# A change to a kernel

A Trainium2 kernel in raw Bass. Each change is traced through the code before it is run; then its result is given, and at the end why.

## The inputs

From the reference program:

~~~python
kernel_name = 'mk_gnn_resnorm_d4_gnn_r8_24d7ff'
~~~

The reference program's inputs, by name, type and shape:

~~~text
x: float32 [512, 512]
src: int32 [16384]
dst: int32 [16384]
edge_attr_4: float32 [16384, 4]
edge_attr_8: float32 [16384, 8]
L0_gnn_W: float32 [8, 64, 512]
L0_gnn_a: float32 [8, 128]
L1_gnn_Wq: float32 [512, 2048]
L1_gnn_bq: float32 [2048]
L1_gnn_Wk: float32 [512, 2048]
L1_gnn_bk: float32 [2048]
L1_gnn_Wv: float32 [512, 2048]
L1_gnn_bv: float32 [2048]
L1_gnn_Wskip: float32 [512, 2048]
L1_gnn_bskip: float32 [2048]
L1_gnn_Wlin: float32 [2048, 512]
L1_gnn_blin: float32 [512]
L1_gnn_gamma: float32 [512]
L1_gnn_beta: float32 [512]
L2_gnn_W_up0: float32 [128, 128]
L2_gnn_W_up1: float32 [128, 128]
L2_gnn_W_mlp1: float32 [8, 64]
L2_gnn_W_mlp2: float32 [64, 64]
L2_gnn_W_mlp3: float32 [64, 64]
L2_gnn_W_mlp4: float32 [64, 512]
L2_gnn_W_out0: float32 [256, 128]
L2_gnn_W_out1: float32 [256, 128]
L3_gnn_W1: float32 [512, 1024]
L3_gnn_att_src1: float32 [4, 256]
L3_gnn_att_dst1: float32 [4, 256]
L3_gnn_b1: float32 [1024]
L3_gnn_W2: float32 [1024, 1024]
L3_gnn_att_src2: float32 [4, 256]
L3_gnn_att_dst2: float32 [4, 256]
L3_gnn_b2: float32 [1024]
L3_gnn_fcW: float32 [1024, 512]
L3_gnn_fcb: float32 [512]
~~~

## The kernel

This version passes the check below. Parts that the changes do not touch are left out, as marked.

~~~python
from contextlib import ExitStack
import concourse.bass as bass
from concourse import mybir
F32 = mybir.dt.float32
F32R = mybir.dt.float32r
BF16 = mybir.dt.bfloat16
F16 = mybir.dt.float16
I32 = mybir.dt.int32
U32 = mybir.dt.uint32
ALU = mybir.AluOpType
ACT = mybir.ActivationFunctionType
AX = mybir.AxisListType
P = 128
N = 512
D = 512
E = 16384
NB = N // P
KB = D // P
ET = E // P
# ... lines 20 to 28 stand in the diff
EPS = 1e-5
H0, F0 = 8, 64
H1 = 4
H3, F3 = 4, 256
W3 = H3 * F3
MUL = 128
HID = 64
SILU_2MOM = 1.679177
GROUP = 8
SPLIT_PASSES = ((0, 0), (0, 1), (1, 0))
class Steps:
    def __init__(self, eng, sem, turn=0, per_turn=0):
        self.eng, self.sem, self.base, self.n, self.per_turn = eng, sem, turn * per_turn, 0, per_turn
    def link(self, instruction):
        self.mark(instruction)
        self.wait()
    def mark(self, instruction):
        instruction.then_inc(self.sem, 1)
        self.n += 1
    def wait(self):
        self.eng.wait_ge(self.sem, self.base + self.n)
    def done(self):
        assert self.n == self.per_turn, self.n
def graph_kernel(nc, x, src, dst, ea, ef, w0, a0, wq, bq, wk, bk, wv, bv, wskip, bskip, wlin, blin, gamma, beta,
# ... lines 53 to 55 left out
    with ctx:
        def sem(name):
            return ctx.enter_context(nc.semaphore(name))
        def sb(name, shape, dt=F32, where=ctx):
            return where.enter_context(nc.sbuf_tensor(name, shape, dt))
        ps = [ctx.enter_context(nc.psum_tensor(f"bank{b}", [P, 512], F32)) for b in range(8)]
        records = nc.dram_tensor("records", [NU * UNIT, REC], F32)
        xup_dram = nc.dram_tensor("xup_dram", [N, 4 * MUL], F32)
        ident = sb("ident", [P, P])
        ones = sb("ones", [P, P])
        iota = sb("iota", [P, N])
        xs = sb("xs", [P, NB, D])
        xT = sb("xT", [P, KB, N])
        count = sb("count", [P, NB, N])
        nomask = sb("nomask", [P, NB, N])
        ln_stat = sb("ln_stat", [P, NB, 6])
# ... lines 72 to 78 stand in the diff
        gamma_b = sb("gamma_b", [P, D])
        s_xbeta, s_xlast, s_h1v = sem("s_xbeta"), sem("s_xlast"), sem("s_h1v")
        s_gate_dve, s_gate_pool, s_gate_sp = sem("s_gate_dve"), sem("s_gate_pool"), sem("s_gate_sp")
        def psum4(b):
            return ps[b][:, :].rearrange("p (c n) -> p c n", c=4)
        def variances(dve, s, s_var):
# ... lines 85 to 88 left out
            dve.tensor_scalar(ln_std[:, :], ln_mv[:, :, 1], EPS, None, ALU.add).then_inc(s_var, 1)
# ... lines 90 to 94 left out
        def layernorm(dve, s, s_var, s_std, src_t, dst_t, s_done):
# ... lines 96 to 98 left out
            for c in range(NB):
                dve.tensor_scalar(dst_t[:, c, :], src_t[:, c, :], ln_mv[:, c, 0:1], ln_r[:, c:c + 1],
                                  ALU.subtract, ALU.mult).then_inc(s_done, 1)
        lay1 = ExitStack()
        wA, wB, wC = ([sb(f"w{n}{part}", [P, KB, D], F32R, lay1) for part in ("_hi", "_lo")] for n in "ABC")
# ... lines 104 to 107 left out
        s_bTp, s_bT = sem("s_bTp"), sem("s_bT")
# ... lines 109 to 120 left out
        def split_weights(pool, i, job, high_done=False):
            half, turn = job % 2, i * (3 - job % 2) + job // 2
            w = split_buffer(job)
            pool.wait_ge(s_stage[half], turn * 16 + 16)
            pool.sem_inc(s_gate_pool, 1)
            if not high_done:
                pool.tensor_scalar(w[0][:, :, :], stage[:, half, :, :], 1.0, 1.0, ALU.mult, ALU.mult).then_inc(s_wh, 1)
# ... lines 128 to 131 left out
        with ExitStack() as c0:
            def t0(name, shape, dt=F32):
                return sb(name, shape, dt, c0)
            iota_i = t0("iota_i", [P, N], I32)
            iota_h = t0("iota_h", [P, N], F16)
            tri = t0("tri", [P, P])
            fill = t0("fill", [P, NU * UNIT // P, REC])
            dst_i, src_i, tmp_i = (t0(n, [P, ET], I32) for n in ("dst_i", "src_i", "tmp_i"))
            dst_f, src_f, blk_f, loc_f, pos_f = (t0(n, [P, ET]) for n in ("dst_f", "src_f", "blk_f", "loc_f", "pos_f"))
            pos_i = t0("pos_i", [P, ET], I32)
# ... lines 142 to 148 stand in the diff
            zero_b = t0("zero_b", [P, N], BF16)
            ohd = t0("ohd", [P, 4, N], BF16)
            ohs = t0("ohs", [P, 4, N], BF16)
            w0_sb = t0("w0_sb", [P, KB, D])
            w0T = t0("w0T", [P, KB, D])
# ... lines 154 to 158 left out
            diag = t0("diag", [P, NB, P])
            tsum = t0("tsum", [P, 2, N])
            esc = t0("esc", [P, 2, N])
            lsc = t0("lsc", [P, 2, N])
# ... lines 163 to 169 stand in the diff
            exT = w0T[:, 2:4, :].rearrange("p b (g n) -> p b g n", g=NB)
            y0 = fill[:, :, :].rearrange("p r k -> p (r k)")[:, 0:NB * D].rearrange("p (c d) -> p c d", c=NB)
            s_idx, s_att, s_x, s_w0, s_a0, s_fill = (sem(n) for n in ("s_idx", "s_att", "s_x", "s_w0", "s_a0", "s_fill"))
            s_const, s_ident, s_iota, s_tot, s_off = (sem(n) for n in ("s_const", "s_ident", "s_iota", "s_tot", "s_off"))
            s_loc, s_pos, s_rec = (sem(n) for n in ("s_loc", "s_pos", "s_rec"))
            s_sent = [sem(f"s_sent{b}") for b in range(2)]
            s_fillset, s_oh, s_ohfree, s_cnt, s_cs, s_sij, s_efhi = (
                sem(n) for n in ("s_fillset", "s_oh", "s_ohfree", "s_cnt", "s_cs", "s_sij", "s_efhi"))
            s_t0, s_t0c, s_xh, s_xhc, s_zero = (sem(n) for n in ("s_t0", "s_t0c", "s_xh", "s_xhc", "s_zero"))
            s_mT, s_mTc = sem("s_mT"), sem("s_mTc")
            s_v0, s_diag, s_sjb, s_ts, s_em, s_ex = (sem(n) for n in ("s_v0", "s_diag", "s_sjb", "s_ts", "s_em", "s_ex"))
            s_nm, s_xT, s_xTc, s_o, s_y, s_lm, s_ri = (sem(n) for n in ("s_nm", "s_xT", "s_xTc", "s_o", "s_y", "s_lm", "s_ri"))
            s_ln0, s_ln0r, s_lnx0, s_xT0, s_xT0c = (sem(n) for n in ("s_ln0", "s_ln0r", "s_lnx0", "s_xT0", "s_xT0c"))
            with nc.Block() as block:
                @block.sync
                def _(sp):
# ... lines 186 to 196 left out
                    sp.dma_start(records.ap().rearrange("(p r) k -> p r k", p=P), fill[:, :, :]).then_inc(s_fill, 16)
# ... lines 198 to 207 left out
                def _(pool):
                    pool.iota(iota_i[:, :], pattern=[[1, N]], base=0, channel_multiplier=0).then_inc(s_iota, 1)
                    pool.memset(ones[:, :], 1.0).then_inc(s_const, 1)
                    pool.memset(ident[:, :], 0.0).then_inc(s_const, 1)
# ... lines 212 to 221 left out
                    pool.tensor_copy(rec[:, :, R_SRC].bitcast(I32), src_i[:, :]).then_inc(s_rec, 1)
                    pool.wait_ge(s_att, 32)
                    pool.tensor_copy(rec[:, :, R_Y:R_SRC], ea_sb[:, :, :]).then_inc(s_rec, 1)
# ... lines 225 to 231 left out
                    def send(tile):
                        group = tile // GROUP
                        b, turn = group % 2, group // 2
# ... lines 235 to 245 left out
                def _(pe):
# ... lines 247 to 262 left out
                    for c in range(NB):
                        pe.matmul(ps[4 + c][:, :], zero_b[:, 0:P], zero_b[:, :], start=True, stop=False,
                                  skip_group_check=True)
# ... lines 266 to 285 left out
                    for c in range(NB):
                        mm = pe.matmul(ps[4 + c][:, :], zero_b[:, 0:P], zero_b[:, :], start=False, stop=True,
                                       skip_group_check=True)
# ... lines 289 to 294 left out
                    def turn(h, c):
# ... lines 296 to 339 left out
                def _(act):
# ... lines 341 to 361 left out
                    def tsum_step(h, c):
                        act.wait_ge(s_sjb, h + 1)
                        act.wait_ge(s_em, h * 4 + c + 1)
                        act.activation(tsum[:, c % 2, :], ps[0][:, :], ACT.Identity,
                                       bias=sij[:, 1, c, bass.ds(h, 1)]).then_inc(s_ts, 1)
# ... lines 367 to 370 left out
                    def evac_step(h, c):
                        act.wait_ge(s_xT, h * 4 + c + 1)
                        act.wait_ge(s_o, h * 4 + c + 1)
                        act.activation(exT[:, c % 2, :, :].rearrange("p g n -> p (g n)"), ps[2 + c % 2][:, :],
                                       ACT.Copy).then_inc(s_xTc, 1)
# ... lines 376 to 394 left out
                    act.activation(bT[:, :, :].rearrange("p a b -> p (a b)"), ps[6][:, 0:48], ACT.Copy).then_inc(s_bT, 1)
                    root(act, s_ln0, s_ln0r)
                @block.vector
                def _(dve):
# ... lines 399 to 412 left out
                    s.link(dve.tensor_tensor(mask_g[:, :, :], blk_f[:, None, :].to_broadcast([P, NG, ET]),
                                             iota[:, 0:NG, None].to_broadcast([P, NG, ET]), ALU.is_equal))
                    for g in range(NG):
                        s.mark(dve.tensor_tensor_scan(scan_g[:, g, :], ones[:, :], mask_g[:, g, :], 0.0,
                                                      ALU.mult, ALU.add))
# ... lines 418 to 437 stand in the diff
                        dve.wait_ge(s_ohfree, tile + 1)
                        dve.tensor_scalar(ohd[:, k, :], iota_h[:, :], dst_f[:, bass.ds(tile, 1)], None, ALU.is_equal)
                        dve.tensor_scalar(ohs[:, k, :], iota_h[:, :], src_f[:, bass.ds(tile, 1)], None,
                                          ALU.is_equal).then_inc(s_oh, 1)
                    with dve.Fori(0, ET // 16 + 1) as i:
# ... lines 443 to 458 left out
                    with dve.Fori(0, NB) as c:
                        for k in range(ET // 8):
                            one_hots(c * (ET // 8) + (ET // 2 + k), k % 4)
                            if k % 4 == 3:
                                step = k // 4
# ... lines 464 to 477 left out
                    dve.tensor_tensor(diag[:, :, :], ident[:, None, :].to_broadcast([P, NB, P]),
                                      sij[:, 0, :, 0:1].to_broadcast([P, NB, P]), ALU.mult).then_inc(s_diag, 1)
# ... lines 480 to 489 left out
                    def diagonal(h):
                        dve.wait_ge(s_ts, h * 4 + 1)
                        dve.tensor_tensor(diag[:, :, :], ident[:, None, :].to_broadcast([P, NB, P]),
                                          sij[:, 0, :, bass.ds(h, 1)].to_broadcast([P, NB, P]), ALU.mult).then_inc(s_diag, 1)
# ... lines 494 to 517 left out
                    def head(h, first=False, last=False):
                        for c in range(NB):
                            ahead = (h, c + 1) if c < NB - 1 else (h + 1, 0)
# ... lines 521 to 544 left out
        with ExitStack() as c1:
# ... lines 546 to 567 left out
            with nc.Block() as block:
# ... lines 569 to 597 left out
                def _(pe):
# ... lines 599 to 607 left out
                    def product(bank, left, lcols, right, start=True, stop=True, wait_last=None):
                        for k in range(KB):
                            if k == KB - 1 and wait_last:
                                wait_last()
                            for n, (a, b) in enumerate(SPLIT_PASSES):
                                mm = pe.matmul(bank, left[a][:, k, lcols], right[b][:, k, :],
                                               start=(start and k == 0 and n == 0),
                                               stop=(stop and k == KB - 1 and n == len(SPLIT_PASSES) - 1),
                                               skip_group_check=True)
# ... lines 617 to 703 left out
                def _(dve):
# ... lines 705 to 715 left out
                    with dve.Fori(0, H1) as i:
# ... lines 717 to 753 left out
                        def v_low(c):
                            dve.wait_ge(s_hi, i * 20 + HV + c + 1)
                            dve.tensor_tensor(q_or_v[1][:, c, :], vt1[:, c % 2, :], q_or_v[0][:, c, :].bitcast(F32),
                                              ALU.subtract).then_inc(s_vlo, 1)
                        for c in range(NB):
# ... lines 759 to 763 left out
                            dve.tensor_tensor(vt1[:, c % 2, :], ps[4 + c][:, :], bvb[:, bass.ds(h, 1), :].rearrange("p a c -> p (a c)"),
                                              ALU.add).then_inc(s_vt, 1)
# ... lines 766 to 769 left out
                        for c in range(NB):
                            dve.wait_ge(s_hi, i * 20 + HT + c + 1)
                            dve.tensor_tensor(k_or_p[1][:, :, c * P:(c + 1) * P], psum4(4 + c),
                                              k_or_p[0][:, :, c * P:(c + 1) * P].bitcast(F32), ALU.subtract).then_inc(s_free, 1)
# ... lines 774 to 785 left out
        b3row = sb("b3row", [W3 // P, 2, P], F32, lay3)
        s_w3 = [sem(f"s_w3_{n}") for n in range(3)]
        s_b3 = sem("s_b3")
        with ExitStack() as c2:
            def t2(name, shape, dt=F32):
                return sb(name, shape, dt, c2)
            wup = t2("wup", [P, 2, MUL])
            EFR = 2 * (R_Y - R_EF)
            EFP = 2 * EFR
            UT = UNIT // P
# ... lines 796 to 801 stand in the diff
            lows = t2("lows", [EFP, 1])
            wmB = t2("wmB", [P, P])
            wmC = t2("wmC", [P, 2, P])
            wm4_sb = t2("wm4_sb", [P, 4 * MUL])
# ... lines 806 to 812 stand in the diff
            hB = t2("hB", [P, UNIT])
            hC = t2("hC", [P, UNIT])
            upper = t2("upper", [P, 1])
# ... lines 816 to 822 stand in the diff
            sg = shared[:, 0:PT * 4 * MUL].rearrange("p (i d) -> p i d", i=PT)
            mT = shared[:, 0:8 * N].rearrange("p (c h n) -> p c h n", c=4, h=2)
            mT4 = shared[:, 8 * N:9 * N]
            y2 = acc[:, 0:NB * D].rearrange("p (c d) -> p c d", c=NB)
            s_w2, s_uT, s_uTc, s_up, s_upc, s_xup = (sem(n) for n in ("s_w2", "s_uT", "s_uTc", "s_up", "s_upc", "s_xup"))
            s_rl = [sem(f"s_rl{b}") for b in range(2)]
            s_ra = [sem(f"s_ra{b}") for b in range(2)]
            s_sg = [sem(f"s_sg{i}") for i in range(PT)]
            s_h3, s_oh2, s_ohy = (sem(n) for n in ("s_h3", "s_oh2", "s_ohy"))
            s_m, s_mc, s_w, s_msg, s_sc, s_fl, s_d2 = (sem(n) for n in ("s_m", "s_mc", "s_w", "s_msg", "s_sc", "s_fl", "s_d2"))
            s_mT2, s_mT2a, s_mT2v, s_o2 = (sem(n) for n in ("s_mT2", "s_mT2a", "s_mT2v", "s_o2"))
            s_x2, s_x3in, s_wm, s_upd, s_upper, s_lows = (
# ... lines 835 to 855 stand in the diff
                        u = group // 2 % 2
                        sp.dma_start(wmA[group * 8:(group + 1) * 8, u * HID:(u + 1) * HID], wm1).then_inc(s_wm, 16)
                    for u in range(2):
                        rows = slice(u * HID, (u + 1) * HID)
                        sp.dma_start(wmB[rows, rows], wm2).then_inc(s_wm, 16)
                        for half in range(2):
                            sp.dma_start(wmC[rows, u, half * HID:(half + 1) * HID], wm3).then_inc(s_wm, 16)
                    load_input(1, 1)
# ... lines 864 to 869 left out
                    def loads(p, b):
                        sp.wait_ge(s_m, (p - 2) * STEPS + 1)
                        sp.sem_inc(s_gate_sp, 1)
                        load_input(p, b)
                        sp.wait_ge(s_sc, (p - 2) * PT + PT + 2)
                        sp.sem_inc(s_gate_sp, 1)
                        load_records(p, b)
# ... lines 877 to 887 left out
                    LOADS = PAIRS // 2 - 1
                    assert LOADS >= W3 // P >= KB and PAIRS == 2 * (LOADS + 1)
                    with sp.Fori(0, KB) as j:
                        loads(j * 2 + 2, 0)
                        weights3(w31_sb, w31, j, s_w3[0])
                        loads(j * 2 + 3, 1)
                        weights3(w32_sb, w32, j, s_w3[1])
                        weights3(fcw_sb, fcw, j, s_w3[2])
                    with sp.Fori(KB, W3 // P) as j:
                        loads(j * 2 + 2, 0)
# ... lines 898 to 906 stand in the diff
                        if i == 0:
                            pool.wait_ge(s_rl[b], turn * 32 + 32)
                            pool.sem_inc(s_gate_pool, 1)
                        u, k = divmod(i, UT)
# ... lines 911 to 913 left out
                    def low_h3(p, b, u):
                        pool.wait_ge(s_mc, p * COPIES + (5, 7)[u])
                        pool.tensor_tensor(h3[:, b, u, :], hC[:, :], h3[:, b, u, :].bitcast(F32), ALU.subtract)\
                            .then_inc(s_h3, 1)
                    def pair(p, turn, b):
                        for i in range(PT):
                            pool.wait_ge(s_msg, p * PT + i + 1)
                            pool.sem_inc(s_gate_pool, 1)
                            gather(turn, 1 - b, i)
                            if i == 5:
                                low_h3(p + 1, 1 - b, 0)
                            if i == 7:
                                low_h3(p + 1, 1 - b, 1)
                    pool.memset(wmA[:, :], 0.0).then_inc(s_lows, 1)
                    pool.memset(wmB[:, :], 0.0).then_inc(s_lows, 1)
                    pool.memset(wmC[:, :, :], 0.0).then_inc(s_lows, 1)
                    pool.wait_ge(s_lows, 3)
                    pool.wait_ge(s_upper, 4)
                    pool.wait_ge(s_wm, 16 * 14)
                    pool.tensor_scalar(wmA_t[:, :], wmA[:, :], lows[:, :], 1.0, ALU.mult, ALU.mult).then_inc(s_lows, 1)
                    pool.wait_ge(s_lows, 4)
                    pool.tensor_tensor(wmA_s[:, :], wmA[:, :], wmA_t[:, :].bitcast(F32), ALU.subtract).then_inc(s_lows, 1)
                    pool.memset(acc[:, :], 0.0).then_inc(s_lows, 1)
                    low_h3(0, 0, 0)
                    low_h3(0, 0, 1)
                    pool.wait_ge(s_xup, 16 * NB)
                    for i in range(PT):
                        gather(0, 0, i)
                    pair(0, 0, 0)
# ... lines 943 to 945 left out
                    for i in range(PT):
                        pool.wait_ge(s_sg[i], 16 * PAIRS)
                def turn_features(pe):
                    for c in range(NB):
                        pe.wait_ge(s_x2, c + 1)
                        for m in range(4):
                            part = xs[:, c, 0:MUL] if m == 0 else xs[:, c, MUL + m - 1:D:3]
# ... lines 953 to 963 left out
                def _(pe):
                    def edge_mlp(p, turn, b, step):
                        if step == 0:
                            pe.wait_ge(s_ra[b], turn * 64 + 64)
                            if not isinstance(turn, int) or p > 0:
# ... lines 969 to 1020 stand in the diff
                    edge_mlp(0, 0, 0, 1)
                    turn_features(pe)
                    edge_mlp(0, 0, 0, 2)
                    up_features(pe)
# ... lines 1025 to 1039 stand in the diff
                        for j in range(4 if n < 8 else NG):
                            if n < 8:
                                c, g = n // 2, (n % 2) * 4 + j
                                mm = pe.transpose(ps[4 + n % 4][:, j * P:(j + 1) * P],
                                                  acc[:, g * ACC_W + c * MUL:g * ACC_W + (c + 1) * MUL], ident[:, :])
# ... lines 1045 to 1050 left out
                    for c in range(NB):
                        nodes = slice(c * P, (c + 1) * P)
                        for m in range(4):
# ... lines 1054 to 1057 left out
                            for n, (t, half) in enumerate(terms):
                                mm = pe.matmul(ps[c][:, m * MUL:(m + 1) * MUL], t, wout[:, min(m, 1), half, :],
                                               start=(n == 0), stop=(n == len(terms) - 1))
                        mm.then_inc(s_o2, 1)
                @block.scalar
# ... lines 1063 to 1071 stand in the diff
                            act.activation((hA, hB)[step - 1][:, :], src_ps[:, :], ACT.Silu,
                                           scale=(8 ** -0.5, SILU_2MOM * HID ** -0.5)[step - 1]).then_inc(s_mc, 1)
                        else:
                            u = step - 3
                            if u or not isinstance(p, int) or p > 0:
                                act.wait_ge(s_h3, p * 2 + u)
                            act.activation(hC[:, :], src_ps[:, :], ACT.Silu, scale=SILU_2MOM * HID ** -0.5).then_inc(s_mc, 1)
                            act.wait_ge(s_mc, p * COPIES + (4, 6)[u])
                            act.activation(h3[:, b, u, :], hC[:, :], ACT.Copy, scale=upper[:, :]).then_inc(s_mc, 1)
                    def rows(p, b, i):
# ... lines 1082 to 1084 left out
                        if not isinstance(p, int) or p * PT + i >= OHB:
                            act.wait_ge(s_sc, p * PT + i - OHB + 1 + 2)
                        for m in range(4):
                            ins = act.activation(ohy[:, i % OHB, m, :], oh[:, u, k, :], ACT.Copy,
                                                 scale=rb[:, b, u, k, R_Y + m:R_Y + m + 1])
                        ins.then_inc(s_ohy, 1)
                    def pair(p, b, more=True):
                        for i in range(PT):
                            if i + 2 < PT:
                                rows(p, b, i + 2)
                            elif more:
                                rows(p + 1, 1 - b, i + 2 - PT)
                            if more and i in STEP_AT:
                                edge_mlp(p + 1, 1 - b, STEP_AT[i])
                    root(act, s_ln1a, s_ln1ar)
                    act.wait_ge(s_upper, 4)
                    edge_mlp(0, 0, 0)
                    root(act, s_ln1b, s_ln1br)
                    edge_mlp(0, 0, 1)
                    act.wait_ge(s_uT, 1)
                    for m in (0, 1):
                        act.activation(uT[:, m, :], ps[m][:, :], ACT.Copy).then_inc(s_uTc, 1)
                    edge_mlp(0, 0, 2)
                    for c in (0, 2):
                        act.wait_ge(s_up, c + 1)
                        act.activation(xup[:, c, :], ps[c][:, :], ACT.Copy, scale=MUL ** -0.5).then_inc(s_upc, 1)
# ... lines 1111 to 1119 left out
                    for n in range(0, 9, 2):
# ... lines 1121 to 1125 left out
                        else:
                            act.activation(mT4, ps[4 + n % 4][:, :], ACT.Copy).then_inc(s_mT2a, 1)
                    root(act, s_ln2, s_ln2r)
                @block.vector
                def _(dve):
                    dve.memset(upper[0:HID, :], 0.0).then_inc(s_upper, 1)
                    dve.memset(upper[HID:P, :], 1.0).then_inc(s_upper, 1)
                    dve.memset(lows[0:EFR, :], 0.0).then_inc(s_upper, 1)
                    dve.memset(lows[EFR:EFP, :], 1.0).then_inc(s_upper, 1)
                    h1 = uT
                    s = Steps(dve, s_h1v, 1, NB)
                    variances(dve, s, s_ln1a)
                    for c in range(NB):
                        s.mark(dve.scalar_tensor_tensor(h1[:, c, :], ps[c][:, :], ln_mv[:, c, 0:1], gamma_b[:, :],
                                                        ALU.subtract, ALU.mult))
                    dve.wait_ge(s_ln1ar, 1)
# ... lines 1142 to 1157 left out
                    dve.tensor_tensor(wm4_s[1][:, :], wm4_sb[:, :], wm4_s[0][:, :].bitcast(F32), ALU.subtract).then_inc(s_w4, 1)
# ... lines 1159 to 1161 left out
                    for c in (1, 3):
                        dve.wait_ge(s_up, c + 1)
                        dve.tensor_scalar(xup[:, c, :], ps[c][:, :], MUL ** -0.5, None, ALU.mult).then_inc(s_upd, 1)
                    dve.wait_ge(s_lows, 6)
                    def one_hots(p, turn, b, u):
                        if u == 0:
                            dve.wait_ge(s_rl[b], turn * 32 + 32)
                        if not isinstance(p, int) or p > 0:
                            dve.wait_ge(s_ohy, (p * 2 + u - 1) * UT)
                            dve.sem_inc(s_gate_dve, 1)
                        dve.tensor_tensor(oh[:, u, :, :], iota[:, None, 0:GW].to_broadcast([P, UT, GW]),
# ... lines 1173 to 1215 stand in the diff
                                        ps[4 + n % 4][:, :].rearrange("p (j h n) -> p h j n", j=4, h=2)).then_inc(s_mT2v, 1)
                    for c in range(NB):
                        dve.wait_ge(s_o2, c + 1)
                        sc2 = 1.0 / (16.0 * 10.0)
                        s.mark(dve.scalar_tensor_tensor(y2[:, c, 0:MUL], ps[c][:, 0:MUL], sc2, xs[:, c, 0:MUL], ALU.mult, ALU.add))
                        dve.scalar_tensor_tensor(y2[:, c, MUL:].rearrange("p (v m) -> p m v", m=3),
                                                 ps[c][:, MUL:].rearrange("p (m v) -> p m v", m=3), sc2,
                                                 xs[:, c, MUL:].rearrange("p (v m) -> p m v", m=3),
                                                 ALU.mult, ALU.add).then_inc(s_o2c, 1)
                        s.wait()
                        dve.wait_ge(s_o2c, c + 1)
# ... lines 1227 to 1229 left out
        with ExitStack() as c3:
# ... lines 1231 to 1246 left out
            s_att3, s_b3p, s_b3T, s_loops, s_y3, s_out = (sem(n) for n in ("s_att3", "s_b3p", "s_b3T", "s_loops", "s_y3", "s_out"))
            s_ln3, s_ln3r, s_x3, s_x3c, s_v3 = (sem(n) for n in ("s_ln3", "s_ln3r", "s_x3", "s_x3c", "s_v3"))
            q = {n: sem(f"s3_{n}") for n in ("hp", "hc", "dg", "bc", "t", "l", "e", "nm", "c", "n", "p", "pc", "g", "oc",
                                             "v", "m", "d")}
            NH = 2 * NB
            def conv_tensor(pe, j, w_sb, kc, in_T):
# ... lines 1253 to 1271 left out
                def turn(t, c):
# ... lines 1273 to 1303 left out
            def conv_scalar(act, j, out_T):
# ... lines 1305 to 1323 left out
                def output(t, c):
                    act.wait_ge(q["g"], t * 4 + c + 3)
                    for f in range(FB):
                        row = (t - j * H3) * FB + f
                        ins = act.activation(out_T[:, bass.ds(row, 1), c * P:(c + 1) * P].rearrange("p a n -> p (a n)"),
# ... lines 1329 to 1495 left out
~~~

## The check

Each version is built for the chip and then run in the instruction-level simulator with its race detector on. The run must end, and the outputs must be finite and agree with the reference within bounds. A version can fail by a data race, a semaphore race, a deadlock, NaN or inf, wrong values, a read of memory that it has not written, or a refusal by the build. The simulator fills memory that was never written with NaN and refuses most reads of bytes that still belong to an earlier tile.

## Change 1, to the kernel above

~~~diff
--- before.py
+++ after.py
@@ -20,9 +20,11 @@
 UNIT = 4 * P
 GW = 64
 NG = N // GW
-NU = E // UNIT + NG
+FUNIT = 2 * P
+NF = E // FUNIT + NG
+NU = NF * FUNIT // UNIT
 PAIRS = NU // 2
-assert NU == 2 * PAIRS
+assert NU == 2 * PAIRS and NF * FUNIT == NU * UNIT
 ACC_W = 640
 R_EF, R_LO, R_Y, R_SRC, R_DST, REC = 0, 8, 16, 20, 21, 24
 NEG = -1.0e30
@@ -72,7 +74,7 @@
         ln_mv = sb("ln_mv", [P, NB, 2])
         ln_std = sb("ln_std", [P, NB])
         ln_r = sb("ln_r", [P, NB])
-        ubase = sb("ubase", [P, NU], I32)
+        ubase = sb("ubase", [P, NF], I32)
         s_stage = [sem(f"s_stage{b}") for b in range(2)]
         s_wh, s_split = sem("s_wh"), sem("s_split")
         s_b1 = sem("s_load_bias1")
@@ -142,7 +144,7 @@
             tot = t0("tot", [P, NG])
             sc = t0("sc", [P, 6, NG])
             sc_i = t0("sc_i", [P, 2, NG], I32)
-            ub_f = t0("ub_f", [P, NU])
+            ub_f = t0("ub_f", [P, NF])
             ef_sb = t0("ef_sb", [P, ET, 8])
             ea_sb = t0("ea_sb", [P, ET, 4])
             rec = t0("rec", [P, ET, REC])
@@ -163,7 +165,7 @@
             emx = t0("emx", [P, 2])
             nmx = t0("nmx", [P, 4])
             mask_g, scan_g = (t[:, :, :].rearrange("p j n -> p (j n)").rearrange("p (g t) -> p g t", g=NG) for t in (prod, esc))
-            ub_c = lsc[:, :, :].rearrange("p j n -> p (j n)")[:, 0:NU * NG].rearrange("p (u g) -> p u g", u=NU)
+            ub_c = lsc[:, :, :].rearrange("p j n -> p (j n)")[:, 0:NF * NG].rearrange("p (u g) -> p u g", u=NF)
             ex = w0T[:, 0:2, :]
             rsum = t0("rsum", [P, 4])
             rinv = t0("rinv", [P, 4])
@@ -418,20 +420,20 @@
                     s.wait()
                     dve.tensor_copy(tot[:, :], scan_g[:, :, ET - 1]).then_inc(s_tot, 1)
                     dve.wait_ge(s_off, 1)
-                    s.link(dve.tensor_scalar(sc_i[:, 0, :], ps[2][:, NG:2 * NG], float(UNIT - 1), None, ALU.add))
-                    s.link(dve.tensor_scalar(sc_i[:, 1, :], sc_i[:, 0, :], 9, None, ALU.logical_shift_right))
+                    s.link(dve.tensor_scalar(sc_i[:, 0, :], ps[2][:, NG:2 * NG], float(FUNIT - 1), None, ALU.add))
+                    s.link(dve.tensor_scalar(sc_i[:, 1, :], sc_i[:, 0, :], 8, None, ALU.logical_shift_right))
                     s.link(dve.tensor_copy(sc[:, 0, :], sc_i[:, 1, :]))
                     s.link(dve.tensor_tensor_scan(sc[:, 1, :], ones[:, 0:NG], sc[:, 0, :], 0.0, ALU.mult, ALU.add))
                     s.link(dve.tensor_tensor(sc[:, 2, :], sc[:, 1, :], sc[:, 0, :], ALU.subtract))
-                    s.link(dve.tensor_scalar(sc[:, 3, :], sc[:, 2, :], float(UNIT), -1.0, ALU.mult, ALU.add))
+                    s.link(dve.tensor_scalar(sc[:, 3, :], sc[:, 2, :], float(FUNIT), -1.0, ALU.mult, ALU.add))
                     s.link(dve.tensor_tensor(sc[:, 4, :], ps[2][:, 0:NG], sc[:, 3, :], ALU.add))
                     s.link(dve.tensor_tensor(scan_g[:, :, :], scan_g[:, :, :],
                                              sc[:, 4, :, None].to_broadcast([P, NG, ET]), ALU.add))
                     s.link(dve.tensor_tensor(scan_g[:, :, :], scan_g[:, :, :], mask_g[:, :, :], ALU.mult))
                     s.link(dve.tensor_reduce(pos_f[:, :], scan_g[:, :, :].rearrange("p g t -> p t g"), AX.X, ALU.add))
                     dve.tensor_copy(pos_i[:, :], pos_f[:, :]).then_inc(s_pos, 1)
-                    s.link(dve.tensor_tensor(ub_c[:, :, :], iota[:, 0:NU, None].to_broadcast([P, NU, NG]),
-                                             sc[:, 2, None, :].to_broadcast([P, NU, NG]), ALU.is_ge))
+                    s.link(dve.tensor_tensor(ub_c[:, :, :], iota[:, 0:NF, None].to_broadcast([P, NF, NG]),
+                                             sc[:, 2, None, :].to_broadcast([P, NF, NG]), ALU.is_ge))
                     s.link(dve.tensor_reduce(ub_f[:, :], ub_c[:, :, :], AX.X, ALU.add))
                     s.link(dve.tensor_scalar(ubase[:, :], ub_f[:, :], float(ACC_W), -float(ACC_W), ALU.mult, ALU.add))
                     def one_hots(tile, k):
@@ -796,6 +798,9 @@
             PT = 2 * UT
             NBLK = 8
             OHB = 4
+            MSGB = 4
+            FT = FUNIT // P
+            MLP_BANK, EXTRA_BANK = 3, 2
             wmA = t2("wmA", [EFP, P])
             wmA_t = t2("wmA_t", [EFP, P], F32R)
             wmA_s = t2("wmA_s", [EFP, P], F32R)
@@ -806,7 +811,7 @@
             wm4_s = [t2(f"wm4{part}", [P, 4 * MUL], F32R) for part in ("_hi", "_lo")]
             wout = t2("wout", [P, 2, 2, MUL])
             rb = t2("rb", [P, 2, 2, UT, REC])
-            ra = t2("ra", [P, 2, UT, 2, 2, R_Y - R_EF])
+            ra = t2("ra", [P, 2, UT, 2, R_Y - R_EF])
             shared = t2("shared", [P, 9 * N])
             efT = t2("efT", [EFP, UNIT], F32R)
             hA = t2("hA", [P, UNIT])
@@ -816,7 +821,7 @@
             h3 = t2("h3", [P, 2, 2, UNIT], F32R)
             oh = t2("oh", [P, 2, UT, GW])
             ohy = t2("ohy", [P, OHB, 4, GW])
-            msg = t2("msg", [P, 2, NBLK, MUL])
+            msg = t2("msg", [P, MSGB, NBLK, MUL])
             acc = t2("acc", [P, NG * ACC_W])
             uT = shared[:, 0:4 * N].rearrange("p (m n) -> p m n", m=4)
             xup = shared[:, 4 * N:8 * N].rearrange("p (c d) -> p c d", c=NB)
@@ -835,21 +840,23 @@
                 sem(n) for n in ("s_x2", "s_x3in", "s_wm", "s_upd", "s_upper", "s_lows"))
             s_ln1a, s_ln1ar, s_ln1b, s_ln1br, s_ln2, s_ln2r = (
                 sem(n) for n in ("s_ln1a", "s_ln1ar", "s_ln1b", "s_ln1br", "s_ln2", "s_ln2r"))
-            s_w4, s_gate_pe, s_o2c = (sem(n) for n in ("s_w4", "s_gate_pe", "s_o2c"))
+            s_w4, s_gate_pe, s_o2c, s_flx = (sem(n) for n in ("s_w4", "s_gate_pe", "s_o2c", "s_flx"))
             STEPS, COPIES = 5, 7
-            STEP_AT = {0: 0, 1: 1, 3: 2, 4: 3, 6: 4}
+            STEP_AT = {0: 0, 1: 1, 2: 2, 4: 3, 6: 4}
             with nc.Block() as block:
                 @block.sync
                 def _(sp):
                     def edges(u):
-                        return records.ap()[bass.ds(u * UNIT, UNIT), :].rearrange("(p t) k -> p t k", p=P)
+                        return records.ap()[bass.ds(u * UNIT, UNIT), :].rearrange("(h p t) k -> p h t k", h=UNIT // FUNIT, p=P)
                     def load_input(p, b):
                         for u in range(2):
-                            for copy in range(2):
-                                sp.dma_start(ra[:, b, :, copy, u, :], edges(p * 2 + u)[:, :, R_EF:R_Y]).then_inc(s_ra[b], 16)
+                            for h in range(UNIT // FUNIT):
+                                sp.dma_start(ra[:, b, h * FT:(h + 1) * FT, u, :], edges(p * 2 + u)[:, h, :, R_EF:R_Y])\
+                                    .then_inc(s_ra[b], 16)
                     def load_records(p, b):
                         for u in range(2):
-                            sp.dma_start(rb[:, b, u, :, :], edges(p * 2 + u)).then_inc(s_rl[b], 16)
+                            sp.dma_start(rb[:, b, u, :, :].rearrange("p (h t) k -> p h t k", h=UNIT // FUNIT), edges(p * 2 + u))\
+                                .then_inc(s_rl[b], 16)
                     load_input(0, 0)
                     sp.wait_ge(s_lows, 3)
                     for group in range(8):
@@ -898,9 +905,7 @@
                         weights3(w32_sb, w32, j, s_w3[1])
                         loads(j * 2 + 3, 1)
                         weights3(fcw_sb, fcw, j, s_w3[2])
-                    with sp.Fori(W3 // P, LOADS) as j:
-                        loads(j * 2 + 2, 0)
-                        loads(j * 2 + 3, 1)
+                    assert LOADS == W3 // P
                 @block.gpsimd
                 def _(pool):
                     def gather(turn, b, i):
@@ -969,52 +974,57 @@
                                 pe.wait_ge(s_mc, p * COPIES - 1)
                             pe.sem_inc(s_gate_pe, 1)
                             for k in range(UT):
-                                mm = pe.transpose(ps[6][0:EFP, k * P:(k + 1) * P],
-                                                  ra[:, b, k, :, :, :].rearrange("p a u k -> p (a u k)"), ident[:, :])
+                                mm = pe.transpose(ps[MLP_BANK][0:EFP, k * P:(k + 1) * P],
+                                                  ra[:, b, k, None, :, :].to_broadcast([P, 2, 2, R_Y - R_EF]), ident[:, :])
                         else:
-                            pe.wait_ge(s_mc, p * COPIES + min(step, 3))
+                            pe.wait_ge(s_mc, p * COPIES + step)
                             pe.sem_inc(s_gate_pe, 1)
                             w, t = ((wmA_s[:, :], efT), (wmB[:, :], hA), (wmC[:, 0, :], hB), (wmC[:, 1, :], hB))[step - 1]
-                            mm = pe.matmul(ps[6 + step % 2][:, :], w, t[:, :], start=True, stop=True)
+                            mm = pe.matmul(ps[MLP_BANK][:, :], w, t[:, :], start=True, stop=True)
                         mm.then_inc(s_m, 1)
                     def weights(p, b, i):
                         u, k = divmod(i, UT)
                         if k == 0:
                             pe.wait_ge(s_h3, p * 2 + u + 1)
-                        if not isinstance(p, int) or p * PT + i >= 2:
-                            pe.wait_ge(s_msg, p * PT + i - 1)
+                        if not isinstance(p, int) or p * PT + i >= 4:
+                            pe.wait_ge(s_msg, p * PT + i - 3)
                         for part in range(2):
-                            mm = pe.matmul(ps[4 + i % 2][:, :], h3[:, b, u, k * P:(k + 1) * P], wm4_s[part][:, :],
+                            mm = pe.matmul(ps[4 + i % 4][:, :], h3[:, b, u, k * P:(k + 1) * P], wm4_s[part][:, :],
                                            start=(part == 0), stop=(part == 1))
                         mm.then_inc(s_w, 1)
                     def scatter(p, i):
-                        u, k = divmod(i, UT)
+                        unit, k = p * (PT // FT) + i // FT, i % FT
                         if k == 0:
-                            pe.wait_ge(s_fl, p * 2 + u + 1)
+                            pe.wait_ge(s_fl, unit + 1)
                         pe.wait_ge(s_msg, p * PT + i + 1)
                         pe.wait_ge(s_ohy, p * PT + i + 1)
                         pe.sem_inc(s_gate_pe, 1)
-                        rows, m = ohy[:, i % OHB, :, :], msg[:, i % 2, :, :]
-                        main, extra = ps[u], ps[2 + u]
+                        rows, m = ohy[:, i % OHB, :, :], msg[:, i % MSGB, :, :]
+                        main, extra = ps[i // FT % 2], ps[EXTRA_BANK]
                         lower = ((main, 0, 0, 0), (main, 1, 0, 2), (main, 2, 0, 3), (main, 3, 0, 4), (extra, 0, 1, 5))
                         upper_ = ((main, 0, 1, 1), (main, 1, 2, 1), (main, 2, 3, 1), (main, 3, 2, 6), (main, 3, 3, 7))
                         for n in range(5):
+                            if n == 4 and k == 0:
+                                pe.wait_ge(s_flx, unit + 1)
+                                pe.sem_inc(s_gate_pe, 1)
                             bank, col, y, blk = lower[n]
                             pe.matmul(bank[0:GW, col * MUL:(col + 1) * MUL], rows[:, y, :], m[:, blk, :],
-                                      start=(k == 0 and n in (0, 4)), stop=(k == UT - 1 and n >= 3), skip_group_check=True)
+                                      start=(k == 0 and n in (0, 4)), stop=(k == FT - 1 and n >= 3), skip_group_check=True)
                             bank, col, y, blk = upper_[n]
                             mm = pe.matmul(bank[GW:P, col * MUL:(col + 1) * MUL], rows[:, y, :], m[:, blk, :],
-                                           start=(k == 0 and n == 0), stop=(k == UT - 1 and n == 4), skip_group_check=True)
+                                           start=(k == 0 and n == 0), stop=(k == FT - 1 and n == 4), skip_group_check=True)
                         mm.then_inc(s_sc, 1)
                     def pair(p, turn, b, more=True):
-                        for i in range(PT):
-                            if i < PT - 1:
-                                weights(p, b, i + 1)
-                            elif more:
-                                weights(p + 1, 1 - b, 0)
-                            if more and i in STEP_AT:
-                                edge_mlp(p + 1, turn, 1 - b, STEP_AT[i])
-                            scatter(p, i)
+                        for i in range(0, PT, 2):
+                            for ahead in (i + 2, i + 3):
+                                if ahead < PT:
+                                    weights(p, b, ahead)
+                                elif more:
+                                    weights(p + 1, 1 - b, ahead - PT)
+                            for j in (i, i + 1):
+                                if more and j in STEP_AT:
+                                    edge_mlp(p + 1, turn, 1 - b, STEP_AT[j])
+                                scatter(p, j)
                     pe.wait_ge(s_wm, 16 * 14)
                     pe.wait_ge(s_lows, 5)
                     edge_mlp(0, 0, 0, 0)
@@ -1025,15 +1035,16 @@
                     edge_mlp(0, 0, 0, 3)
                     edge_mlp(0, 0, 0, 4)
                     pe.wait_ge(s_w4, 1)
-                    weights(0, 0, 0)
                     pe.wait_ge(s_upc, 2)
                     pe.wait_ge(s_upd, 2)
+                    weights(0, 0, 0)
+                    weights(0, 0, 1)
                     pair(0, 0, 0)
                     with pe.Fori(0, PAIRS // 2 - 1) as j:
                         pair(j * 2 + 1, j + 1, 1)
                         pair(j * 2 + 2, j + 1, 0)
                     pair(PAIRS - 1, 0, 1, more=False)
-                    pe.wait_ge(s_fl, NU + 2)
+                    pe.wait_ge(s_fl, NF + 2)
                     for n in range(9):
                         if n >= 4:
                             pe.wait_ge(s_mT2v if n % 2 else s_mT2a, (n - 4) // 2 + 1)
@@ -1063,9 +1074,10 @@
                 def _(act):
                     act.sem_inc(s_sc, 2)
                     act.sem_inc(s_fl, 2)
+                    act.sem_inc(s_flx, 1)
                     def edge_mlp(p, b, step):
                         act.wait_ge(s_m, p * STEPS + step + 1)
-                        src_ps = ps[6 + step % 2]
+                        src_ps = ps[MLP_BANK]
                         if step == 0:
                             act.activation(efT[:, :], src_ps[0:EFP, :], ACT.Copy).then_inc(s_mc, 1)
                         elif step < 3:
@@ -1173,43 +1185,46 @@
                                           rb[:, b, u, :, R_DST:R_DST + 1].to_broadcast([P, UT, GW]), ALU.is_equal)\
                             .then_inc(s_oh2, 1)
                     def messages(p, turn, i):
-                        feat, w, out_ = sg[:, i, :], ps[4 + i % 2], msg[:, i % 2, :, :]
-                        dve.wait_ge(s_sc, p * PT + i + 1)
+                        feat, w, out_ = sg[:, i, :], ps[4 + i % 4], msg[:, i % MSGB, :, :]
+                        if not isinstance(p, int) or p * PT + i >= MSGB:
+                            dve.wait_ge(s_sc, p * PT + i - MSGB + 1 + 2)
                         dve.wait_ge(s_sg[i], turn * 16 + 16)
                         dve.wait_ge(s_w, p * PT + i + 1)
                         dve.sem_inc(s_gate_dve, 1)
                         dve.tensor_tensor(out_[:, 0:2, :], w[:, 0:2 * MUL].rearrange("p (a v) -> p a v", a=2),
                                           feat[:, None, 0:MUL].to_broadcast([P, 2, MUL]), ALU.mult)
-                        for part in range(2):
-                            ins = dve.tensor_tensor(out_[:, 2 + part * 3:5 + part * 3, :],
-                                                    w[:, None, (2 + part) * MUL:(3 + part) * MUL].to_broadcast([P, 3, MUL]),
-                                                    feat[:, MUL:].rearrange("p (m v) -> p m v", m=3), ALU.mult)
-                        ins.then_inc(s_msg, 1)
-                    def flush(unit, u):
+                        dve.tensor_tensor(out_[:, 2:, :].rearrange("p (a m) v -> p a m v", a=2),
+                                          w[:, 2 * MUL:].rearrange("p (a v) -> p a v", a=2)[:, :, None, :].to_broadcast([P, 2, 3, MUL]),
+                                          feat[:, MUL:].rearrange("p (m v) -> p m v", m=3)[:, None, :, :].to_broadcast([P, 2, 3, MUL]),
+                                          ALU.mult).then_inc(s_msg, 1)
+                    def flush(unit, side):
                         base = dve.value_load(ubase[0:1, bass.ds(unit, 1)], min_val=0, max_val=(NG - 1) * ACC_W)
-                        dve.wait_ge(s_sc, unit * UT + UT + 2)
+                        dve.wait_ge(s_sc, unit * FT + FT + 2)
+                        t = acc[0:GW, bass.ds(base + 4 * MUL, MUL)]
+                        dve.tensor_tensor(t, ps[EXTRA_BANK][0:GW, 0:MUL], t, ALU.add).then_inc(s_flx, 1)
                         t = acc[:, bass.ds(base, 4 * MUL)]
-                        dve.tensor_tensor(t, ps[u][:, :], t, ALU.add)
-                        t = acc[0:GW, bass.ds(base + 4 * MUL, MUL)]
-                        dve.tensor_tensor(t, ps[2 + u][0:GW, 0:MUL], t, ALU.add).then_inc(s_fl, 1)
-                    def pair(p, pturn, turn, b, first=False, more=True):
+                        dve.tensor_tensor(t, ps[side][:, :], t, ALU.add).then_inc(s_fl, 1)
+                    def pair(p, turn, b, more=True):
                         for i in range(PT):
-                            messages(p, pturn, i)
-                            if i == 0 and not first:
-                                flush(p * 2 - 1, 1)
-                            if i == 4:
-                                flush(p * 2, 0)
-                            if i == 1:
-                                one_hots(p, pturn // 2 if isinstance(pturn, int) else turn - (1 - b), b, 1)
-                            if i == 5 and more:
+                            unit = p * (PT // FT) + i // FT
+                            if i + 2 < PT:
+                                messages(p, p, i + 2)
+                            elif more:
+                                messages(p + 1, p + 1, i + 2 - PT)
+                            if i % FT == 1:
+                                flush(unit, i // FT % 2)
+                            if i == 0:
+                                one_hots(p, 0, b, 1)
+                            if i == 4 and more:
                                 one_hots(p + 1, turn, 1 - b, 0)
                     one_hots(0, 0, 0, 0)
-                    pair(0, 0, 0, 0, first=True)
+                    messages(0, 0, 0)
+                    messages(0, 0, 1)
+                    pair(0, 0, 0)
                     with dve.Fori(0, PAIRS // 2 - 1) as j:
-                        pair(j * 2 + 1, j * 2 + 1, j + 1, 1)
-                        pair(j * 2 + 2, j * 2 + 2, j + 1, 0)
-                    pair(PAIRS - 1, PAIRS - 1, 0, 1, more=False)
-                    flush(NU - 1, 1)
+                        pair(j * 2 + 1, j + 1, 1)
+                        pair(j * 2 + 2, j + 1, 0)
+                    pair(PAIRS - 1, 0, 1, more=False)
                     for n in range(1, 9, 2):
                         dve.wait_ge(s_mT2, n + 1)
                         dve.tensor_copy(mT[:, n // 2, :, 4 * GW:].rearrange("p h (j n) -> p h j n", j=4),
~~~

### Trace

1. The hunks, in order.
- Constants: `FUNIT`=256, `NF`=64+8=72, `NU`=72*256/512=36, `PAIRS`=18.
- `ubase`, `ub_f` and `ub_c` become NF wide.
- Position arithmetic: FUNIT and shift 8.
- New names `MSGB`=4, `FT`=2, `MLP_BANK`=3, `EXTRA_BANK`=2.
- `ra` loses its copy dimension. `msg` goes from 2 to 4 slots.
- New semaphore `s_flx`; `STEP_AT` moves step 2 from 3 to 2.
- Loads use the `(h p t)` layout. The third `sp.Fori` is removed.
- PE: transpose from a broadcast `ra`; every MLP step in bank 3; weights in banks 4..7; scatter per flush unit; a new `pair` order; startup order; final wait `NF + 2`.
- ACT: `s_flx` base of 1, source bank 3.
- DVE: messages two ahead in two multiplies, flush per two tiles.

2. Sizes. Padded edges are at most 16384+8*255=18424, and NF*256=18432 holds them. `ub_c` takes 72*8=576 of the 1024 floats in `lsc`. `fill` holds 144*24=3456 floats, above the 2048 of `y0`. LOADS=18/2-1=8 equals W3//P=8, so both asserts hold and the removed loop's range would have been empty. `msg` grows 8 KiB per partition and `ra` shrinks 1 KiB; the total cannot be formed because allocations are left out.

3. Positions. Shift 8 divides by 256. Group start is `sc[2]`*256-1 plus a one-based rank. For `ubase`, the number of group starts at or below u, less one, times 640 gives the group. Bases for u=0..71 are all written, and flush reads unit 0..71. These agree.

4. Loads. `edges(u)` covers 512 rows, with h=2, p=128, t=2. The slice `[:, h, :, R_EF:R_Y]` is [128,2,16], and `ra[:, b, h*2:h*2+2, u, :]` is [128,2,16]. Per pair there are 2*2=4 DMAs, 64 counts, matching `turn * 64 + 64`. `rb` slot k=h*2+t holds the same edge as `ra` slot k, so features and indices agree. Tiles 0 and 1 of a unit are now one 256-row flush unit, which lies in one group.

5. The transpose operand has dims 2(step 0),2,16, in the former row order copy*32+u*16+k. The values match `wmA`'s 64 rows. Does the builder take this unflattened shape? The Trainium skill describes an operand as a start plus step/count pairs in a 4-D layout, which this fits; the builder's own shape test is not visible.

6. Message operands. The output is [P,2,3,128], with one input from PSUM and one from SBUF. Only one tensor input is PSUM, so the operands are legal. `sg` broadcasts over a; w column 2*MUL+a*MUL+v goes to block 2+3a+m. This is the old mapping.

7. Steady state, MLP bank. Step s waits `s_mc >= p*7+s`. The increments are: step 0 one, step 1 one, step 2 one, step 3 two, step 4 two. Step 4 waits for 4, meaning hC of step 3 has been made and bank 3 has been read. The next pair's step 0 waits for p*7-1, which includes the previous step 4's hC. Each bank-3 write within the chain follows the ACT read before it.

8. Steady state, scatter and flush. For unit 0, `s_fl >= 1` and `s_flx >= 1` pass by the bases 2 and 1. For unit 5, `s_fl >= 6` means four flushes done, so unit 3, the previous user of bank 1, is out. `s_flx >= 6` means five done, so unit 4 has left bank 2. Flush(5) waits `s_sc >= 5*2+4=14`, or 12 scatters, tiles 0..11. For the last unit 71, `s_sc >= 146` equals 144 tiles plus 2. The final `s_fl >= 74` is 72+2.

9. Can the lookahead lock? PE at i=0 of a pair issues weights 2 and 3, which need messages four tiles before their own. DVE message g waits for scatter g-4. Flush of tiles 0,1 is issued after message 3, whose demand on scatters is only scatter -1 of the pair. At i=6 weights(p+1,0) need `s_h3` of unit 0. That needs step 3, issued at j=4, and Pool's `low_h3` after message 5. All precede. No cycle appears.

10. Weight banks: tile g uses 4+g%4 and waits `s_msg >= g-3`, so message g-4 has read that bank. `msg` slot g%4 waits `s_sc >= g-1`, i.e. g-3 scatters, which covers g-4. Both close.

11. Startup is where bank 3 has other users. At the head of this block DVE runs `s.mark(dve.scalar_tensor_tensor(h1[:, c, :], ps[c][:, :], ...))` for c=0..3, so c=3 reads bank 3, holding layer 1's output on all 128 partitions. Does PE hold back its first bank-3 write until then? PE issues `pe.wait_ge(s_wm, 16 * 14)`, `pe.wait_ge(s_lows, 5)`, then edge_mlp(0,0,0,0) with `s_ra[0] >= 64`, and transposes into `ps[3][0:64, ...]`.

12. Follow those waits. `s_wm` counts DMAs from SP. `s_lows` 1..5 are Pool operations; Pool waits `s_upper >= 4`, whose four increments are DVE memsets issued before the variances and before the h1 reads. `s_ra[0]` counts SP loads gated by nothing from DVE. In step 0 with p=0 the `s_mc` wait is skipped. So nothing places DVE's read of bank 3 before PE's write to it. Previously this step went to bank 6, outside 0..3.

13. A second place. After step 1's matmul in bank 3, PE runs `turn_features`, whose results ACT and DVE take from `ps[m]`: ACT copies `ps[m]` for m 0 and 1, and the m loop has range 4. Step 1's result is read by ACT from bank 3. The output operand of `turn_features` is in left-out lines, so this stays a suspicion.

14. A third, with printed lines. DVE does `dve.tensor_scalar(xup[:, c, :], ps[c][:, :], ...)` for c=1,3 after `s_up >= c+1`. PE's order is `up_features(pe)`, edge_mlp step 3 into bank 3, step 4, and only later `pe.wait_ge(s_upd, 2)`. Step 3 waits `s_mc >= 3`, supplied by ACT's hB copy of step 2. That says nothing about DVE's `xup[:, 3]` read. PE may overwrite bank 3 with start=True while or before DVE reads it. Before, step 3 used bank 7.

15. Would the same bank at other addresses help? No: the first transposes cover partitions 0..63 and all 512 columns, so bytes overlap. The Trainium skill also says a TensorE write with a VectorE read in one bank and quadrant raises a collision, and that engines are ordered only by semaphores.

16. Weighing. Index mapping, unit counts and the steady pipeline hold. The fault is the startup use of bank 3 by the edge MLP against DVE's h1 and xup reads, unordered by any printed wait. It is a race the detector should see on either timing, ahead of any wrong output. A build refusal over the broadcast transpose or space is possible but less supported. The forecast is a data race on PSUM bank 3.

Verdict before the run: it fails with a data race (chance of passing: 5 in 100).

### Result

The version was refused by the build.

~~~text
AssertionError: matmul: the stationary operand (lhsT) lowers to [[256, 128], [0, 2], [1, 32]], which must be a [K, M] pattern with exactly one free dimension (got 3 dims including the partition dim); slice or rearrange lhsT so its free dims merge (the compiler back end: "RHS AP can only have one free dimension")
  line 1508, in kernel: graph_kernel(nc, *args)
  line 968, in graph_kernel: @block.tensor
  line 1030, in _: edge_mlp(0, 0, 0, 0)
  line 977, in edge_mlp: mm = pe.transpose(ps[MLP_BANK][0:EFP, k * P:(k + 1) * P],
~~~

## Trying a fix

The build rejects the transpose's stationary operand, [[256, 128], [0, 2], [1, 32]]: 128 partitions, a zero-step copy dimension of 2, and 32 values. The steps 0 and 1 cannot merge, and lhsT permits one free dimension. Dropping `ra`'s copy dimension and adding `to_broadcast` set this off. Two 32-column transposes, written to partitions 0..31 and 32..63, supply both copies while keeping the smaller `ra`.

The refusal hides the bank 3 overlaps of steps 11 to 14. Pair 0 needs banks 6 and 7, and PE must wait for `s_mc` 6 before weights reuse them. One further order is missing: flush(u+1) reads `acc` after scatters needing message tiles issued before flush(u), `s_fl` only through flush(u-1), and flush(u)'s earlier `s_flx`. The main add needs its predecessor's `s_fl`.

~~~diff
--- before.py
+++ after.py
@@ -802,4 +802,6 @@
             FT = FUNIT // P
             MLP_BANK, EXTRA_BANK = 3, 2
+            def mlp_bank(p, step):
+                return 6 + step % 2 if isinstance(p, int) and p == 0 else MLP_BANK
             wmA = t2("wmA", [EFP, P])
             wmA_t = t2("wmA_t", [EFP, P], F32R)
@@ -975,11 +977,12 @@
                             pe.sem_inc(s_gate_pe, 1)
                             for k in range(UT):
-                                mm = pe.transpose(ps[MLP_BANK][0:EFP, k * P:(k + 1) * P],
-                                                  ra[:, b, k, None, :, :].to_broadcast([P, 2, 2, R_Y - R_EF]), ident[:, :])
+                                for copy in range(2):
+                                    mm = pe.transpose(ps[mlp_bank(p, step)][copy * EFR:(copy + 1) * EFR, k * P:(k + 1) * P],
+                                                      ra[:, b, k, :, :].rearrange("p u k -> p (u k)"), ident[:, :])
                         else:
                             pe.wait_ge(s_mc, p * COPIES + step)
                             pe.sem_inc(s_gate_pe, 1)
                             w, t = ((wmA_s[:, :], efT), (wmB[:, :], hA), (wmC[:, 0, :], hB), (wmC[:, 1, :], hB))[step - 1]
-                            mm = pe.matmul(ps[MLP_BANK][:, :], w, t[:, :], start=True, stop=True)
+                            mm = pe.matmul(ps[mlp_bank(p, step)][:, :], w, t[:, :], start=True, stop=True)
                         mm.then_inc(s_m, 1)
                     def weights(p, b, i):
@@ -1038,4 +1041,5 @@
                     pe.wait_ge(s_upc, 2)
                     pe.wait_ge(s_upd, 2)
+                    pe.wait_ge(s_mc, COPIES - 1)
                     weights(0, 0, 0)
                     weights(0, 0, 1)
@@ -1078,5 +1082,5 @@
                     def edge_mlp(p, b, step):
                         act.wait_ge(s_m, p * STEPS + step + 1)
-                        src_ps = ps[MLP_BANK]
+                        src_ps = ps[mlp_bank(p, step)]
                         if step == 0:
                             act.activation(efT[:, :], src_ps[0:EFP, :], ACT.Copy).then_inc(s_mc, 1)
@@ -1204,4 +1208,5 @@
                         dve.tensor_tensor(t, ps[EXTRA_BANK][0:GW, 0:MUL], t, ALU.add).then_inc(s_flx, 1)
                         t = acc[:, bass.ds(base, 4 * MUL)]
+                        dve.wait_ge(s_fl, unit + 2)
                         dve.tensor_tensor(t, ps[side][:, :], t, ALU.add).then_inc(s_fl, 1)
                     def pair(p, turn, b, more=True):
~~~

Each transpose now has one 32-element free dimension, and together they fill all 64 rows that ACT reads. Pair 0 leaves bank 3 alone; `s_mc` 6 covers both hC reads before weights enter banks 6 and 7. `s_fl` reaches unit+2 from earlier flushes only, so that wait cannot lock. Remaining risks are SBUF space for four message slots, the builder's view of the four-dimensional message multiply, and left-out startup waits. A pass is more likely than not. Chance of passing: 66 in 100.

The patched version was refused by the build.

~~~text
DOES NOT COMPILE: (Matmult: I-3651)Source Kernel "kernel:"File "kernel.py",line 980 [INTERNAL_ERROR] [NCC_IBIR151] PSUM partition on transpose matrix multiplication outputs must be 0, got partition 32 instead!
[cut]
~~~

### A second try, on top of the first

The run shows that the first patch removed the three-dimensional operand, but fell short at its output. NCC_IBIR151 wants partition 0 for a transpose output and got 32. With `EFR` = 2 * 16 = 32, `copy` = 1 selected rows 32..63, so the second `pe.transpose` was illegal whatever its operand shape.

The repair must place the second copy at partition 32 without transpose mode. An ordinary matmul computes lhsT.T @ rhs; with the identity as rhs it gives `ra`'s values transposed, and the printed scatter already writes ordinary matmuls at partition `GW` = 64. Copy 0 stays a transpose at partition 0. The second write starts and ends its own group, keeping the smaller `ra` and its four loads per pair.

~~~diff
--- before.py
+++ after.py
@@ -977,7 +977,9 @@
                             pe.sem_inc(s_gate_pe, 1)
                             for k in range(UT):
-                                for copy in range(2):
-                                    mm = pe.transpose(ps[mlp_bank(p, step)][copy * EFR:(copy + 1) * EFR, k * P:(k + 1) * P],
-                                                      ra[:, b, k, :, :].rearrange("p u k -> p (u k)"), ident[:, :])
+                                bank, cols = ps[mlp_bank(p, step)], slice(k * P, (k + 1) * P)
+                                edge_in = ra[:, b, k, :, :].rearrange("p u k -> p (u k)")
+                                pe.transpose(bank[0:EFR, cols], edge_in, ident[:, :])
+                                mm = pe.matmul(bank[EFR:EFP, cols], edge_in, ident[:, :], start=True, stop=True,
+                                               skip_group_check=True)
                         else:
                             pe.wait_ge(s_mc, p * COPIES + step)
~~~

Transpose mode now writes only at partition 0, and the identity matmul fills quadrant 1, an allowed column tile. No later column adds to an earlier one, so the cleared bits do no harm. The last matmul still signals after all earlier writes. Finite records keep the product free of NaN. The remaining risks are a further verifier rule, the message multiply's pattern, and startup order behind left-out lines. A pass is somewhat more likely than a failure. Chance of passing: 69 in 100.

The patched version passed the check.

The run confirms that both operand copies now build and that the whole patch passes; it was not run on a chip. The patch cures the refused operand, at the price of an extra matmul per two tiles of 128 edges. For pair 0 it gives up the single MLP bank and holds even `weights(0, 0, 0)` for `s_mc` 6, though bank 6 is first needed by tile 2.

No run tested the bank move or the `s_mc` and `s_fl` waits alone, so neither race is proven; step 13's overlap rests on left-out lines. "from earlier flushes only" is false: `act.sem_inc(s_fl, 2)` supplies two counts.

## Why change 1 failed

The deciding rule comes from the builder: a stationary operand is a [K, M] pattern, so its free dims must merge into one. Before change 1 the copies were stored, and `"p a u k -> p (a u k)"` gave one contiguous run of 64.

The second run adds a rule for the other end of the instruction, from the back end's verifier: a transpose has to write from PSUM partition 0. The old single transpose started there and filled all 64 rows.

On a chip. The build refuses this version, so no program exists and nothing reaches a chip.

The trace in hindsight. Step 5 visited the right operand, wrote its dims as "2(step 0),2,16" and closed it with "which this fits". It tested only the general 4-D layout, which does not establish what a stationary operand may be, and left the builder's shape test open. Two signs called for more: the old line flattened the same operand explicitly, and a step-0 dim cannot be flattened with its neighbours. Step 16 then ranked a refusal below a race, though the build comes before any run.

The fault named in steps 11, 12 and 14, bank 3 written by the MLP before DVE's `h1` and `xup` reads, was never run: both refusals came first, and the patched version already keeps pair 0 in banks 6 and 7. The printed waits support the concern, but `up_features` and other lines are left out. Step 8 counted the flushes right and did not ask what orders one main add into `acc` before the next; that too was mended without being tested alone.

To carry over. When a change replaces stored copies by a broadcast view in a transpose or as lhsT, lower the operand to step/count pairs and check that its free dims merge into one; a step-0 repeat beside a contiguous run does not. When the transpose is then split, check the start partition of each output as well.
